# A change to a kernel

A Trainium2 kernel in raw Bass. Each change is traced through the code before it is run; then its result is given, and at the end why.

## The inputs

From the reference program:

~~~python
kernel_name = 'mk_adaln_d1_jaxref_r8_bd6605'
_drawn_inputs = setup_inputs
def setup_inputs(seed: int=0):
    np.random.seed(seed)
    _w = jnp.asarray
    def _L0_attn_setup():
        import jax, jax.numpy as jnp
        import numpy as np
        B, S, HID = (2, 256, 512)
        H, P, N, G, K = (128, 64, 128, 8, 4)
        INTER = H * P
        CONV_DIM = INTER + 2 * G * N
        CHUNK = 128
        EPS = 1e-05
        DT_MIN, DT_MAX = (0.0, 100.0)
        def _segsum(a):
            c = a.shape[-1]
            s = jnp.cumsum(a, axis=-1)
            diff = s[..., :, None] - s[..., None, :]
            mask = jnp.tril(jnp.ones((c, c), dtype=bool))
            return jnp.where(mask, diff, -jnp.inf)
        key = jax.random.key(seed)
        ks = jax.random.split(key, 4)
        proj = INTER + CONV_DIM + H
        return {'x': jax.random.normal(ks[0], (B, S, HID), jnp.float32), 'in_proj_w': jax.random.normal(ks[1], (proj, HID), jnp.float32) * 0.02, 'conv_w': jax.random.normal(ks[2], (CONV_DIM, 1, K), jnp.float32) * 0.2, 'conv_b': jnp.zeros((CONV_DIM,), jnp.float32), 'dt_bias': jnp.ones((H,), jnp.float32), 'A_log': jnp.log(jnp.arange(1, H + 1, dtype=jnp.float32)), 'D': jnp.ones((H,), jnp.float32), 'norm_w': jnp.ones((INTER,), jnp.float32), 'out_proj_w': jax.random.normal(ks[3], (HID, INTER), jnp.float32) * 0.02}
    _L0_attn_in = _L0_attn_setup()
    def _L0_ffn_setup():
        import jax, jax.numpy as jnp
        import numpy as np
        key = jax.random.key(seed)
        k1, k2, k3 = jax.random.split(key, 3)
        d_in, d_out = (512, 512)
        x = jax.random.normal(k1, (8, 128, d_in), dtype=jnp.float32)
        weight = jax.random.normal(k2, (d_out, d_in), dtype=jnp.float32) * (1.0 / np.sqrt(d_in))
        bias = jax.random.uniform(k3, (d_out,), dtype=jnp.float32, minval=-1.0 / np.sqrt(d_in), maxval=1.0 / np.sqrt(d_in))
        return {'x': x, 'weight': weight, 'bias': bias}
    _L0_ffn_in = _L0_ffn_setup()
    _L0_c = _w((lambda *s: np.random.randn(*s).astype(np.float32) * 0.05)(1, 512))
    _L0_wmod = _w((lambda *s: np.random.randn(*s).astype(np.float32) * 0.05)(512, 6 * 512) * 512 ** (-0.5))
    _d = {'L0_attn_x': _L0_attn_in['x'], 'L0_attn_in_proj_w': _L0_attn_in['in_proj_w'], 'L0_attn_conv_w': _L0_attn_in['conv_w'], 'L0_attn_conv_b': _L0_attn_in['conv_b'], 'L0_attn_dt_bias': _L0_attn_in['dt_bias'], 'L0_attn_A_log': _L0_attn_in['A_log'], 'L0_attn_D': _L0_attn_in['D'], 'L0_attn_norm_w': _L0_attn_in['norm_w'], 'L0_attn_out_proj_w': _L0_attn_in['out_proj_w'], 'L0_ffn_weight': _L0_ffn_in['weight'], 'L0_ffn_bias': _L0_ffn_in['bias'], 'L0_c': _L0_c, 'L0_wmod': _L0_wmod}
    _x0 = _d['L0_attn_x']
    _d['L0_attn_x'] = jax.random.normal(jax.random.fold_in(jax.random.key(seed), 1), (1, 1024, 512), dtype=_x0.dtype)
    del _x0
    return _d
def setup_inputs(seed=0):
    import zlib
    import numpy as np
    out = dict(_drawn_inputs(seed))
    spreads = {'L0_attn_conv_b': (0.0, 0.1),
     'L0_attn_dt_bias': (1.0, 0.6),
     'L0_attn_D': (1.0, 0.2),
     'L0_attn_norm_w': (1.0, 0.2)}
    factors = {'L0_attn_A_log': 8.0, 'L0_ffn_bias': 8.0}
    for name, (base, spread) in spreads.items():
        noise = np.random.default_rng([zlib.crc32(name.encode()), seed]).standard_normal(out[name].shape)
        drawn = base * np.exp(spread * noise) if base else spread * noise
        out[name] = jnp.asarray(drawn.astype(out[name].dtype))
    for name, factor in factors.items():
        out[name] = (out[name] * factor).astype(out[name].dtype)
    return out
~~~

## The kernel

This version passes the check below. Parts that the changes do not touch are left out, as marked.

~~~python
from contextlib import ExitStack
import concourse.bass as bass
from concourse import mybir
TOK, HID = 1024, 512
HEADS, HDIM, STATE = 128, 64, 128
GROUPS, TAPS, CHUNK = 8, 4, 128
INTER = HEADS * HDIM
NK = HID // 128
BLOCK = 512
NBLK = INTER // BLOCK
NCT = BLOCK // 128
BH = BLOCK // HDIM
HALF = 512
NZ = HALF // CHUNK
NT = TOK // 128
EPS = 1e-5
UPG = 4
FILLS0, FILLS = 11, 26
SROWS = 16
def adaln_mamba_ffn(nc: bass.Bass, x, w_in, w_out, blk_par, bc_par, dt_bias, a_log, c_col, w_mod,
                    w_ffn, b_ffn, ident_in, never_in, rows_in, cols_in, sel_in, out):
    F, R, BF = mybir.dt.float32, mybir.dt.float32r, mybir.dt.bfloat16
    ALU, ACT = mybir.AluOpType, mybir.ActivationFunctionType
    ctx = ExitStack()
    with ctx:
# ... lines 26 to 34 left out
        xc = sb("xc", [128, NCT, HALF])
        gate = sb("gate", [128, NCT, HALF])
# ... lines 37 to 46 left out
        bt = sb("bt", [128, TOK])
        craw = sb("craw", [128, TOK])
        ct = sb("ct", [128, TOK])
# ... lines 50 to 54 left out
        ident = sb("ident", [128, 128])
# ... lines 56 to 61 left out
        tail = sb("tail", [128, NCT, TAPS - 1])
        bctail = sb("bctail", [128, 2, TAPS - 1])
# ... lines 64 to 70 left out
        bank = [ctx.enter_context(nc.psum_tensor(f"bank{i}", [128, 512], F)) for i in range(8)]
# ... lines 72 to 84 left out
        v_modc, v_dt, v_dtt, v_split, v_dtc = sem("v_modc"), sem("v_dt"), sem("v_dtt"), sem("v_split"), sem("v_link")
# ... lines 86 to 97 left out
        t_gate, t_x, t_bc = sem("t_gate"), sem("t_x"), sem("t_bc")
        t_xt, t_out, t_st, t_ss = sem("t_xt"), sem("t_out"), sem("t_st"), sem("t_ss")
        t_btr, t_cb = sem("t_btr"), sem("t_cb")
        t_diff, t_ea, t_yo, t_yd = sem("t_diff"), sem("t_ea"), sem("t_yo"), sem("t_yd")
        a_w, a_gate, a_tap, a_bctap = sem("a_w"), sem("a_gate"), sem("a_tap"), sem("a_bctap")
        a_silu, a_bcsilu, a_l = sem("a_silu"), sem("a_bcsilu"), sem("a_l")
        a_ea, a_hi, a_sq = sem("a_ea"), sem("a_hi"), sem("a_sq")
        v_conv, v_bcconv, v_tap, v_bclink = sem("v_conv"), sem("v_bcconv"), sem("v_taps"), sem("v_bctaps")
        v_xdt, v_xw, v_prev = sem("v_xdt"), sem("v_xw"), sem("v_prev")
        v_acc, v_accin, v_ss, v_var = sem("v_acc"), sem("v_accin"), sem("v_ss"), sem("v_gvar")
        v_cbm, v_bl, v_m, v_t1, v_t2, v_lo = (sem("v_cbm"), sem("v_bl"), sem("v_m"), sem("v_t1"), sem("v_t2"),
                                              sem("v_lo"))
        p_w, p_dec, p_t3, p_g, p_ss, p_rstd = (sem("p_w"), sem("p_dec"), sem("p_t3"), sem("p_g"), sem("p_ss"),
                                               sem("p_rstd"))
        UNITS = UPG * GROUPS
        def ge(eng, s, value):
            if not (isinstance(value, int) and value <= 0):
                eng.wait_ge(s, value)
        def toks(hf, z=0, n=NZ):
            return slice(hf * HALF + z * CHUNK, hf * HALF + (z + n) * CHUNK)
        def chunk(z):
            return slice(z * CHUNK, (z + 1) * CHUNK)
# ... lines 120 to 126 left out
        CONV_B, SKIP, NORM = TAPS, TAPS + 1, TAPS + 2
        def par(b, j, k):
            i = j * (TAPS + 3) + k
            return bpar[:, b, i:i + 1]
        def bcp(m, k):
            i = m * (TAPS + 1) + k
            return bcpar[:, i:i + 1]
# ... lines 134 to 140 left out
        W_SLOTS = {"x": (wx_hi, wx_lo), "g": (wg_hi, wg_lo), "o": (wo_hi, wo_lo)}
# ... lines 142 to 148 left out
        def fills(g, c, phase, last):
            u, nb, hf = UPG * g + c, 2 * g + c // 2, c % 2
# ... lines 151 to 157 left out
            if phase == 0:
                k0 = 4 if c == 1 else 16
                r = [("x", j, X0 + NCT * (nb + 1) + j, k0 + j, t_x, 4 * (u + 1)) for j in range(NCT)]
                if c == 3:
                    r += [("g", 0, B0 + g + 1, 20, t_gate, 4 * u + 1), ("g", 1, C0 + g + 1, 21, t_gate, 4 * u + 2)]
                return r
            k0 = 8 if c == 1 else 22
            free = [(t_gate, 4 * (u + 1))] * NCT
            if c == 3:
                free[0], free[1] = (t_bc, 4 * (g + 1) + 2), (t_bc, 4 * (g + 1) + 4)
            return [("g", j, NCT * (nb + 1) + j, k0 + j, *free[j]) for j in range(NCT)]
        def filled(g, k):
            return FILLS0 + FILLS * g + k + 1
        def proj_items(c, last):
            if last and c == 3:
                return [[], [], [], []]
            if c == 3:
# ... lines 175 to 180 stand in the diff
            def fill(src, k, g):
                n = FILLS0 + FILLS * g + k
                s = (FILLS0 + k) % 2
                ge(sp, p_w, n - 1)
# ... lines 185 to 187 left out
            def unit_params(nb, hf):
                p = hf
                rsrc = row(rows_d, nb)
                for q in range(4):
                    sp.dma_start(rt[p][32 * q:32 * q + 4, :].bitcast(F), rsrc[q, 0:4, toks(hf)]).then_inc(d_par[p], 16)
                    sp.dma_start(rt[p][32 * q + 12:32 * q + 16, :].bitcast(F), rsrc[q, 4:8, toks(hf)]).then_inc(d_par[p], 16)
                nsrc = row(neg_d[hf], nb)
# ... lines 195 to 197 left out
                wsrc = row(dtw_d, nb)
# ... lines 199 to 209 left out
            def load_mod(v):
                if mods[v] is None:
                    sp.dma_start(bt[:, :], w_mod[v, :, 0:TOK]).then_inc(d_mod[v], 16)
                    sp.dma_start(craw[:, :], w_mod[v, :, TOK:2 * TOK]).then_inc(d_mod[v], 16)
# ... lines 214 to 217 left out
            sp.dma_start(ct[:, 0:HALF], rows_in).then_inc(d_raw, 16)
            sp.dma_start(ct[:, HALF:HALF + 256], cols_in).then_inc(d_raw, 16)
            sp.dma_start(ct[:, HALF + 256:HALF + 384], sel_in).then_inc(d_raw, 16)
# ... lines 221 to 236 left out
            for m in range(2):
                src = flat(g_lo, 2 * m, 2 * m + 2).bitcast(F)
                for f in range(2):
                    for i in range(2):
                        sp.dma_start(neg_d[f, :, :, m, :, i, :].rearrange("b q z s -> (b q) z s"),
                                     src[i:HEADS:2, toks(f)].rearrange("p (z s) -> p z s", z=NZ)).then_inc(d_scr, 16)
# ... lines 243 to 253 left out
            def group(g, last):
                for c in range(UPG):
                    u, nb, hf = UPG * g + c, 2 * g + c // 2, c % 2
# ... lines 257 to 259 left out
                    if hf == 0 and not (last and c == 2):
                        ge(sp, v_lo, 4 * u)
                        sp.dma_start(bpar[:, (c // 2 + 1) % 2, :], row(blk_par, nb + 1)).then_inc(d_bpar, 16)
# ... lines 263 to 277 left out
            sp.dma_start(gate[:, 0, :], b_ffn.broadcast_to((128, HID))).then_inc(d_fin, 16)
            for t in range(NT):
                sp.dma_start((xc if t < 4 else prev)[:, t % 4, :], xt[t, :, :]).then_inc(d_xr[t], 16)
# ... lines 281 to 288 left out
        def _(te):
# ... lines 290 to 295 left out
            def in_proj(b, slots, j, hf):
                hi, lo = slots
                return split_product(bank[b][:, :], lambda k: hi[:, j, k * 128:(k + 1) * 128],
                                     lambda k: lo[:, j, k * 128:(k + 1) * 128],
                                     lambda k: h_hi[:, k, toks(hf)], lambda k: h_lo[:, k, toks(hf)])
            def build_h(s, tile):
                for i in range(2 * NK):
# ... lines 303 to 305 left out
                    ge(te, s["v_h"], i - 3)
                    for z in range(NZ):
                        last = nc.tensor.transpose(bank[i % 4][:, chunk(z)],
                                                   tile(NZ * hf + z)[:, k * 128:(k + 1) * 128], ident[:, :])
                    last.then_inc(s["t_h"], 1)
            def mod_columns(vs, b):
                for v in vs:
                    te.wait_ge(d_mod[v], 32 if v == 3 else 16)
                    for m in range(NK):
                        for k in range(NK):
                            o = k * HID + m * 128
                            if v == 3:
                                wm = (bt if k < 2 else craw)[:, o % TOK:o % TOK + 128]
                            else:
                                wm = (xdt, gate, xc, None, prev, lm)[v][:, k, m * 128:(m + 1) * 128]
# ... lines 321 to 333 stand in the diff
                    return v_bcconv, 4 * gg + j + 1
                return v_conv, 4 * (2 * nb + hf) + j + 1
            te.wait_ge(a_c, 1)
            mod_columns((0, 1), 7)
            te.wait_ge(d_const, 16 * 5)
            build_h(ln_sems[0], lambda t: acc[:, t, :])
            te.wait_ge(p_w, 1)
            for hf in range(2):
                te.wait_ge(ln_sems[0]["v_hlo"], NK * (hf + 1))
                in_proj(4 + hf, W_SLOTS["o"], 0, hf).then_inc(t_dt, 1)
            te.wait_ge(ln_sems[0]["v_h"], 8)
            mod_columns((2, 3, 4, 5), 6)
            for i, item in enumerate(PRO_ITEMS):
                if item[0] == "bc":
# ... lines 348 to 357 stand in the diff
                        for hf in range(2):
                            if w == 1:
                                te.wait_ge(a_dt, 2)
                            for z in range(NZ):
                                last = nc.tensor.transpose(bank[2 + 2 * w + hf][:, chunk(z)],
                                                           src[:, toks(hf, z, 1)], ident[:, :])
                            last.then_inc(t_dtt, 1)
            def out_proj(u, z):
                if z == 0:
                    te.wait_ge(v_lo, 4 * (u + 1))
                    te.wait_ge(a_ea, 4 * (u + 1))
                    te.wait_ge(v_t1, 4 * (u + 1))
                if z == 1:
                    te.wait_ge(v_t2, 4 * (u + 1))
                if z >= 2:
                    te.wait_ge(v_acc, 4 * u + z - 1)
                split_product(bank[4 + z % 2][:, :], lambda k: g_hi[:, k, chunk(z)], lambda k: g_lo[:, k, chunk(z)],
                              lambda k: wo_hi[:, k, :], lambda k: wo_lo[:, k, :], NCT).then_inc(t_out, 1)
            def sum_squares(u):
                te.wait_ge(p_ss, 3 * (u + 1))
                for z in range(NZ):
                    last = nc.tensor.matmul(bank[6][:, z:z + 1], ssq[:, chunk(z)], ones[:, 0:1],
                                            start=True, stop=True)
                last.then_inc(t_ss, 1)
            def unit(g, c, last, first):
                u, nb, hf = UPG * g + c, 2 * g + c // 2, c % 2
                par_ = hf
# ... lines 385 to 393 stand in the diff
                    q, i = h // 2, h % 2
                    if h == 0:
                        te.wait_ge(d_par[par_], 224 * (nb + 1))
                        te.wait_ge(v_xw, sb0 + 3)
                    elif h == 1:
                        te.wait_ge(v_xdt, 4 * (u + 1))
                        if hf == 0:
                            te.wait_ge(v_xw, sb0 + 4)
                    else:
                        te.wait_ge(a_l, 8 * u + h - 1)
# ... lines 404 to 407 left out
                def exp_a(j):
                    if j == 0:
                        ge(te, v_acc, 4 * (u - 1) + 3)
                    else:
# ... lines 412 to 451 stand in the diff
                        if c == 0:
                            te.wait_ge(v_cbm, 2 * g + z + 1)
                        else:
                            te.wait_ge(a_l, 8 * u)
                    else:
                        te.wait_ge(v_xw, sb0 + z - 1)
                    for j in range(NCT):
# ... lines 459 to 479 stand in the diff
                        diff(2 * j + 2)
                        diff(2 * j + 3)
                        exp_a(j + 1)
                    if j == 0:
                        te.wait_ge(v_prev, sb0 + 3)
                        ge(te, v_ss, u)
                        if c == 0:
                            te.wait_ge(v_bl, 2 * g + 1)
                    else:
                        te.wait_ge(v_t1, 4 * u + j)
                    for z in range(1 - hf, NZ):
                        lst = nc.tensor.matmul(bank[6][:, chunk(z)], prev[:, slot(hf, z), j * 128:(j + 1) * 128],
                                               ct[:, toks(hf, z, 1)], start=True, stop=True)
                    lst.then_inc(t_yo, 1)
                    te.wait_ge(v_m, 8 * u + 2 * j + 2)
                    if j == 0:
                        ge(te, v_acc, 4 * u)
                    else:
                        te.wait_ge(v_t2, 4 * u + j)
                    for z in range(NZ):
                        for i in range(2):
                            h = 2 * j + i
                            lst = nc.tensor.matmul(bank[5][64 * i:64 * i + 64, chunk(z)],
                                                   xdt[:, z, h * HDIM:(h + 1) * HDIM], lm[:, h % 4, chunk(z)],
                                                   start=True, stop=True)
                    lst.then_inc(t_yd, 1)
                    for item in items[j]:
                        if item[0] == "bc":
# ... lines 508 to 514 stand in the diff
                    unit(g, c, last, first and c == 0)
            group(0, False, True)
            with te.Fori(1, GROUPS - 1) as g:
                group(g, False, False)
            group(GROUPS - 1, True, False)
            u = UNITS - 1
            for z in range(NZ):
                out_proj(u, z)
                if z == 0:
                    sum_squares(u)
            for v in range(2):
                te.wait_ge(a_gate if v == 0 else a_gate, 4 * UNITS)
                for k in range(NK):
                    te.wait_ge(v_diag, NK * v + k + 1)
                    lst = nc.tensor.matmul(bank[v][:, k * 128:(k + 1) * 128], ones[:, :], lm[:, v, k * 128:(k + 1) * 128],
                                           start=True, stop=True)
                lst.then_inc(t_row, 1)
            te.wait_ge(v_row, 2)
            te.wait_ge(a_l, 8 * UNITS)
            build_h(ln_sems[1], lambda t: (xc if t < 4 else prev)[:, t % 4, :])
            te.wait_ge(a_sign, 1)
            for t in range(NT):
# ... lines 537 to 541 left out
                for k in range(NK):
                    for hi in range(2):
                        lst = nc.tensor.matmul(bank[4 + t % 2][:, :], (h_hi, h_lo)[hi][:, k, t * 128:(t + 1) * 128],
                                               wo_hi[:, k, :], start=(k == 0 and hi == 0),
                                               stop=(k == NK - 1 and hi == 1))
                lst.then_inc(t_ffn, 1)
        @block.scalar
        def _(se):
            act = nc.scalar.activation
            def split_fill(kind, j, n, s, nth):
                se.wait_ge(d_w[s], 16 * nth)
                act(W_SLOTS[kind][0][:, j, :], raw_w[:, s, :], ACT.Copy).then_inc(a_w, 1)
            def unit_fill(f, g):
# ... lines 555 to 561 stand in the diff
                    m, h2 = j // 2, j % 2
                    if j == 0:
# ... lines 564 to 571 stand in the diff
                se.wait_ge(t_x, 4 * v + j + 1)
                if j == 0 and hf == 0:
# ... lines 574 to 581 stand in the diff
                    se.wait_ge(s["v_h"], i + 1)
                    act(h_hi[:, i % NK, toks(i // NK)], yt[:, i % 2, :], ACT.Copy).then_inc(s["a_h"], 1)
            se.wait_ge(d_const, 16 * 5)
            act(small[:, 4:8], small[:, 0:4], ACT.Silu).then_inc(a_c, 1)
            act(small[:, 10:11], small[:, 9:10], ACT.Exp).then_inc(a_c, 1)
            se.wait_ge(d_raw, 48)
            for dst, src in ((rt[0], ct[:, 0:HALF]), (rt[1], ct[:, 0:HALF]), (lh[0], ct[:, HALF:HALF + 256]),
                             (lh[1], ct[:, HALF:HALF + 256]), (sel, ct[:, HALF + 256:HALF + 384]),
                             (ident_b, ident[:, :]), (never, ct[:, TOK - 128:TOK])):
                act(dst[:, :], src, ACT.Copy).then_inc(a_const, 1)
# ... lines 592 to 595 left out
            for hf in range(2):
                se.wait_ge(t_dt, hf + 1)
                act(cbm[:, toks(hf)], bank[4 + hf][:, :], ACT.Identity, bias=small[:, 8:9]).then_inc(a_dt, 1)
# ... lines 599 to 601 left out
            act(flat(ea, 0, 2), flat(ea, 0, 2), ACT.Exp, scale=-1.0).then_inc(a_dt, 1)
            for n in range(3, 7):
                split_fill("x", n - 3, n, n % 2, n // 2 + 1)
            se.wait_ge(v_split, 1)
# ... lines 606 to 612 stand in the diff
                    for z in range(NT):
                        lst = act(ea[:, z // 4, chunk(z % 4)], xw[:, z // 4, chunk(z % 4)], ACT.Exp, scale=-1.0,
                                  bias=xw[:, z // 4, (z % 4 + 1) * 128 - 1:(z % 4 + 1) * 128])
                    lst.then_inc(a_dt, 1)
                    act(flat(g_hi, 0, 2), flat(xw, 0, 2), ACT.Copy).then_inc(a_dt, 1)
                    se.wait_ge(a_dt, 8)
                    act(flat(g_lo, 0, 2), flat(g_hi, 0, 2).bitcast(F), ACT.Copy, scale=-1.0).then_inc(a_dt, 1)
                    se.wait_ge(a_dt, 6)
                    act(flat(wo_hi, 2, 4), flat(yt, 0, 2), ACT.Copy).then_inc(a_dt, 1)
                    act(small[:, 48:56], flat(yt, 0, 2)[:, CHUNK - 1:TOK:CHUNK], ACT.Copy).then_inc(a_dt, 1)
            for n in range(7, FILLS0):
                if n < 9:
                    se.wait_ge(t_bc, 2 * (n - 6))
# ... lines 626 to 628 left out
            def load_part(u, g1, h1, z):
# ... lines 630 to 634 left out
                se.wait_ge(d_pout[s], 16 * 4 * (g1 + 1))
                se.dma_start(part[:, s, :], part_d[NZ * h1 + z]).then_inc(d_pin[s], 16)
            def store_part(u, h1, z):
                se.wait_ge(v_acc, 4 * (u - 1) + z + 1)
                se.dma_start(part_d[NZ * h1 + z], part[:, z % 2, :]).then_inc(d_pout[z % 2], 16)
            def unit(g, c, last, first):
                u, nb, hf = UPG * g + c, 2 * g + c // 2, c % 2
                g1, b1, h1 = part_at(g, c)
# ... lines 643 to 661 stand in the diff
                        elif z < 3:
                            load_part(u, g1, h1, z + 1)
                    for f in todo[z:z + 1] + (todo[4:] if z == 3 else []):
                        unit_fill(f, g)
                if not first and b1 == 0:
                    store_part(u, h1, 3)
                items, n = proj_items(c, last), 0
                nv, hv = (nb, 1) if hf == 0 else (nb + 1, 0)
                pv = (c // 2) if hf == 0 else (c // 2 + 1) % 2
                todo = fills(g, c, 1, last)
                def decay(h):
                    se.wait_ge(t_diff, 8 * u + h + 1)
                    ge(se, t_yd, 4 * u + h // 2 - 1)
                    act(lm[:, h % 4, :], bank[2 + h % 2][:, :], ACT.Exp).then_inc(a_l, 1)
                def exp_a(j):
                    se.wait_ge(t_ea, 4 * u + j + 1)
                    ge(se, p_t3, 4 * u + j - 1)
                    act(ea[:, j % 2, :], bank[4][:, :], ACT.Copy).then_inc(a_ea, 1)
                def split_g(j):
# ... lines 681 to 685 left out
                    act(g_hi[:, j, :], yt[:, j % 2, :], ACT.Copy, scale=par(c // 2, j, NORM)).then_inc(a_hi, 1)
                    if j == 0:
                        ge(se, t_ss, u)
                    else:
                        ge(se, p_ss, 3 * u + j - 1)
# ... lines 691 to 693 left out
                exp_a(0)
                for j in range(NCT):
                    if j < NCT - 1:
                        decay(2 * j + 2)
                        decay(2 * j + 3)
                        exp_a(j + 1)
                    if j >= 1:
                        split_g(j - 1)
# ... lines 702 to 708 stand in the diff
                            se.wait_ge(d_scr, 16 * 19)
                        unit_fill(f, g)
                split_g(NCT - 1)
            def group(g, last, first):
                for c in range(UPG):
                    unit(g, c, last, first and c == 0)
# ... lines 715 to 728 left out
        def _(ve):
# ... lines 730 to 743 left out
            def scale_h(s, scale, shift):
                for i in range(2 * NK):
# ... lines 746 to 750 left out
                    ts(yt[:, i % 2, :], bank[i % 4][:, :], scale(k), shift(k), ALU.mult, ALU.add)\
                        .then_inc(s["v_h"], 1)
                    for n in ([i - 1] if i else []) + ([i] if i == 2 * NK - 1 else []):
                        ve.wait_ge(s["a_h"], n + 1)
# ... lines 755 to 761 stand in the diff
                    dst, tl, w = (bt, craw)[m][:, toks(h2)], bctail[:, m, :], lambda k: bcp(m, k)
                    ve.wait_ge(a_bctap, 4 * gg + j + 1)
                    done, link, n0 = v_bcconv, v_bclink, 14 * gg + BC_TAPS[j]
                else:
                    v, h2 = 2 * nb + hf, hf
# ... lines 767 to 773 stand in the diff
                for r, (at, src, k) in enumerate(steps):
                    if r:
                        ve.wait_ge(link, n0 + r)
                    stt(dst[:, at], src, w(k), dst[:, at], ALU.mult, ALU.add)\
                        .then_inc(done if r == len(steps) - 1 else link, 1)
# ... lines 779 to 781 left out
            vec.tensor_copy(modc[:, 0:NK], bank[7][:, 0:NK]).then_inc(v_modc, 1)
            ts(modc[:, NK:2 * NK], bank[7][:, NK:2 * NK], 1.0, None, ALU.add).then_inc(v_modc, 1)
            ve.wait_ge(v_modc, 2)
# ... lines 785 to 805 left out
            link(stt(ct[:, :], cbm[:, :], 0.0, fp, ALU.max, ALU.add))
            ts(ct[:, :], ct[:, :], 100.0, 0.0, ALU.min, ALU.max).then_inc(v_dt, 1)
            ve.wait_ge(v_dt, 1)
            link(ts(cbm[:, :], ct[:, :], small[:, 10:11], None, ALU.mult))
            ve.wait_ge(p_const, 2)
            for z in range(NT):
                lst = vec.tensor_tensor_scan(fx[:, chunk(z)], ones[:, :], cbm[:, chunk(z)], 0.0, ALU.mult, ALU.add)
            lst.then_inc(v_split, 1)
# ... lines 814 to 820 stand in the diff
            ve.wait_ge(a_dt, 7)
            tt(fp, fe, ct[:, :], ALU.mult).then_inc(v_dt, 1)
            ve.wait_ge(a_dt, 8)
            link(tt(flat(g_hi, 2, 4), fx, flat(g_hi, 0, 2).bitcast(F), ALU.subtract))
# ... lines 825 to 828 left out
            vec.tensor_copy(modc[:, 2 * NK:6 * NK], bank[6][:, 2 * NK:6 * NK]).then_inc(v_modc, 1)
            pro_items(2, 5)
            for w in range(2):
                for hf in range(2):
                    ve.wait_ge(t_dtt, 2 * w + hf + 1)
                    dst = flat(xdt, 0, 4).rearrange("t (b f w z h) -> t f w z b h", b=NBLK, f=2, w=2, z=NZ)
                    vec.tensor_copy(dst[:, hf, w], bank[2 + 2 * w + hf][:, :].rearrange("t (z b h) -> t z b h", z=NZ, b=NBLK))\
                        .then_inc(v_dtt, 1)
            pro_items(5, 8)
            def accumulate(u, g1, b1, h1, z):
                s = z % 2
                ve.wait_ge(t_out, 4 * (u - 1) + z + 1)
                if b1 == 0:
                    ge(ve, d_pout[s], 16 * (4 * g1 + 2 * h1 + z // 2))
                    vec.tensor_copy(part[:, s, :], bank[4 + s][:, :]).then_inc(v_acc, 1)
                    return
                ve.wait_ge(d_pin[s], 16 * (4 * g1 + 2 * h1 + z // 2 + 1))
                tt(part[:, s, :], bank[4 + s][:, :], part[:, s, :], ALU.add).then_inc(v_accin, 1)
                ve.wait_ge(v_accin, 8 * g1 + 4 * h1 + z + 1)
                if z == 0:
                    ve.wait_ge(p_rstd, 2 * g1 + h1 + 1)
                    ve.wait_ge(p_zero, 1)
                o = acc[:, NZ * h1 + z, :]
                stt(o, part[:, s, :], rstd[:, h1, z:z + 1], o, ALU.mult, ALU.add).then_inc(v_acc, 1)
            def group_sums(u, g1, b1, h1):
                ve.wait_ge(t_ss, u)
                if b1 == 0:
                    vec.tensor_copy(ssv[:, h1, :], bank[6][:, 0:NZ]).then_inc(v_ss, 1)
                    return
                tt(ssv[:, h1, :], bank[6][:, 0:NZ], ssv[:, h1, :], ALU.add).then_inc(v_ss, 1)
                ve.wait_ge(v_ss, u)
                ts(rstd[:, h1, :], ssv[:, h1, :], 1.0 / (INTER // GROUPS), EPS, ALU.mult, ALU.add).then_inc(v_var, 1)
# ... lines 861 to 864 left out
            def unit(g, c, last, first):
                u, nb, hf = UPG * g + c, 2 * g + c // 2, c % 2
                g1, b1, h1 = (g - 1, 1, 1) if c == 0 else (g, (c - 1) // 2, (c - 1) % 2)
                sb0 = states_before(nb, hf)
                def new_state(z):
                    ve.wait_ge(t_st, sb0 + z + 1)
                    o = prev[:, slot(hf, z + 1), :]
                    if hf == 0 and z == 0:
                        ge(ve, t_yo, 4 * u)
                        vec.tensor_copy(o, bank[7][:, :]).then_inc(v_prev, 1)
# ... lines 875 to 882 stand in the diff
                        vec.tensor_copy(cbm[:, toks(h2)], bank[2 + h2][:, :]).then_inc(v_cbm, 1)
                    for h2 in range(2):
                        ve.wait_ge(t_btr, 2 * g + h2 + 1)
                        vec.tensor_copy(bt[:, toks(h2)], bank[6 + h2][:, :]).then_inc(v_bl, 1)
                for z in range(NZ):
                    ve.wait_ge(t_xt, 4 * u + z + 1)
                    if z == 0:
                        ve.wait_ge(d_par[hf], 224 * (nb + 1))
                        ge(ve, t_yd, 4 * u)
                        ge(ve, t_st, sb0)
                    if z >= 2:
                        ve.wait_ge(t_st, sb0 + z - 1)
                    src = by_head(bank[2 + z % 2][:, :])
                    tt(by_head(xdt[:, z, :]), src, heads(dtw[:, hf], 0, z), ALU.mult).then_inc(v_xdt, 1)
# ... lines 897 to 907 stand in the diff
                nv, hv = (nb, 1) if hf == 0 else (nb + 1, 0)
                pv = (c // 2) if hf == 0 else (c // 2 + 1) % 2
                def mix(h):
                    ve.wait_ge(a_l, 8 * u + h + 1)
                    if h == 0 and c == 0:
                        ve.wait_ge(v_cbm, 2 * g + 2)
                    tt(lm[:, h % 4, :], lm[:, h % 4, :], cbm[:, toks(hf)], ALU.mult).then_inc(v_m, 1)
                def lower_g(j):
                    ve.wait_ge(a_hi, 4 * u + j + 1)
                    if j == 0:
                        ge(ve, t_out, 4 * u)
                    stt(g_lo[:, j, :], yt[:, j % 2, :], par(c // 2, j, NORM), g_hi[:, j, :].bitcast(F),
# ... lines 920 to 922 left out
                cols = slice(0 if hf else CHUNK, HALF)
                for j in range(NCT):
                    if j < NCT - 1:
# ... lines 926 to 928 left out
                    ge(ve, a_sq, 4 * u + j - 1)
                    ge(ve, v_lo, 4 * u + j - 1)
                    stt(yt[:, j % 2, :], xc[:, j, :], par(c // 2, j, SKIP), bank[5][:, :], ALU.mult, ALU.add)\
                        .then_inc(v_t2, 1)
                    ve.wait_ge(t_yo, 4 * u + j + 1)
                    ve.wait_ge(a_ea, 4 * u + j + 1)
                    tt(ea[:, j % 2, cols], bank[6][:, cols], ea[:, j % 2, cols], ALU.mult).then_inc(v_t1, 1)
# ... lines 936 to 942 stand in the diff
                for c in range(UPG):
                    unit(g, c, last, first and c == 0)
            group(0, False, True)
            with ve.Fori(1, GROUPS - 1) as g:
                group(g, False, False)
            group(GROUPS - 1, True, False)
            group_sums(UNITS, GROUPS - 1, 1, 1)
# ... lines 950 to 974 left out
            normalise(ln_sems[1], lambda t: acc[:, t, :], lambda t: (xc if t < 4 else prev)[:, t % 4, :],
# ... lines 976 to 980 left out
            for t in range(NT):
# ... lines 982 to 985 left out
                tt(o, bank[4 + t % 2][:, :], gate[:, 0, :], ALU.add).then_inc(v_y, 1)
# ... lines 987 to 990 left out
        def _(po):
            tt = nc.gpsimd.tensor_tensor
            def lower(kind, j, s, value):
                po.wait_ge(a_w, value)
                hi, lo = W_SLOTS[kind]
                tt(lo[:, j, :], raw_w[:, s, :], hi[:, j, :].bitcast(F), ALU.subtract).then_inc(p_w, 1)
# ... lines 997 to 1015 left out
            def group_rstd(g1, h1):
                po.wait_ge(v_var, 2 * g1 + h1 + 1)
                tt(rstd[:, h1, :], rstd[:, h1, :], mhalf[:, 0:NZ], ALU.pow).then_inc(p_rstd, 1)
            def unit(g, c, last, first):
                u, nb, hf = UPG * g + c, 2 * g + c // 2, c % 2
                sb0 = states_before(nb, hf)
# ... lines 1022 to 1024 left out
                for z in range(NZ):
                    if z >= 1 - hf and z < NZ - hf:
                        if z == 1 - hf:
                            po.wait_ge(d_par[hf], 224 * (nb + 1))
                            ge(po, t_yo, 4 * u)
                        po.wait_ge(v_prev, sb0 + z)
# ... lines 1031 to 1043 left out
                for j in range(NCT):
                    po.wait_ge(v_t1, 4 * u + j + 1)
                    tt(yt[:, j % 2, cols], yt[:, j % 2, cols], ea[:, j % 2, cols], ALU.add).then_inc(p_t3, 1)
                    po.wait_ge(p_t3, 4 * u + j + 1)
                    po.wait_ge(a_gate, 4 * u + j + 1)
                    tt(yt[:, j % 2, :], yt[:, j % 2, :], gate[:, j, :], ALU.mult).then_inc(p_g, 1)
# ... lines 1050 to 1109 left out
~~~

## The check

Each version is built for the chip and then run in the instruction-level simulator with its race detector on. The run must end, and the outputs must be finite and agree with the reference within bounds. A version can fail by a data race, a semaphore race, a deadlock, NaN or inf, wrong values, a read of memory that it has not written, or a refusal by the build. The simulator fills memory that was never written with NaN and refuses most reads of bytes that still belong to an earlier tile.

## Change 1, to the kernel above

~~~diff
--- before.py
+++ after.py
@@ -175,6 +175,12 @@
                 return [[("bc", 0), ("bc", 1)], [("bc", 2), ("bc", 3), ("x", 0)], [("x", 1), ("x", 2)], [("x", 3)]]
             return [[("x", j)] for j in range(NCT)]
         PRO_ITEMS = [("bc", m) for m in range(4)] + [("x", j) for j in range(NCT)]
+        def gate_bank(c, z):
+            return (c + z) % 2
+        def item_bank(c, i):
+            return (c % 2, (c + 1) % 2, 7, c % 2, (c + 1) % 2, 7, (c + 1) % 2, c % 2)[i]
+        def bank_before(c, i):
+            return next((n for n in range(i - 1, -1, -1) if item_bank(c, n) == item_bank(c, i)), None)
         block = ctx.enter_context(nc.Block())
         @block.sync
         def _(sp):
@@ -321,13 +327,12 @@
                             last = nc.tensor.matmul(bank[b][:, v * NK + m:v * NK + m + 1], wm,
                                                     small[:, 4 + k:5 + k], start=(k == 0), stop=(k == NK - 1))
                 last.then_inc(t_mod, 1)
-            def project(item, i, nb, hf, wait_bank, g_bc):
+            def project(item, b, hf):
                 kind, j = item
-                wait_bank(i)
                 if kind == "bc":
-                    in_proj(i % 2, W_SLOTS["g"], j // 2, j % 2).then_inc(t_bc, 1)
+                    in_proj(b, W_SLOTS["g"], j // 2, j % 2).then_inc(t_bc, 1)
                 else:
-                    in_proj(i % 2, W_SLOTS["x"], j, hf).then_inc(t_x, 1)
+                    in_proj(b, W_SLOTS["x"], j, hf).then_inc(t_x, 1)
             def item_done(item, nb, hf, gg):
                 kind, j = item
                 if kind == "bc":
@@ -348,10 +353,11 @@
                     te.wait_ge(p_w, 2 + item[1] // 2)
                 else:
                     te.wait_ge(p_w, 4 + item[1])
-                def pro_bank(i):
-                    if i >= 2:
-                        te.wait_ge(*item_done(PRO_ITEMS[i - 2], 0, 0, 0))
-                project(item, i, 0, 0, pro_bank, 0)
+                if bank_before(3, i) is not None:
+                    te.wait_ge(*item_done(PRO_ITEMS[bank_before(3, i)], 0, 0, 0))
+                if i == 2:
+                    te.wait_ge(v_modc, 2)
+                project(item, item_bank(3, i), 0)
                 if i == 4:
                     for w, src in enumerate((ct, flat(part, 0, 2))):
                         te.wait_ge(v_dt, 1 + w)
@@ -385,9 +391,12 @@
                 sb0 = states_before(nb, hf)
                 def states(z):
                     te.wait_ge(v_xw, sb0 + z + 1)
-                    ge(te, v_prev, sb0 + z)
-                    if hf == 0 and c == 0 and z == 0:
+                    if z == 0 and c == 0:
                         te.wait_ge(v_bl, 2 * g + 2)
+                    elif z == 0:
+                        te.wait_ge(v_conv, 4 * u + 3)
+                    else:
+                        te.wait_ge(v_prev, sb0 + z)
                     nc.tensor.matmul(bank[7][:, :], bt[:, toks(hf, z, 1)], xw[:, z % 2, :],
                                      start=True, stop=True).then_inc(t_st, 1)
                 def diff(h):
@@ -412,40 +421,31 @@
                         te.wait_ge(a_ea, 4 * u + j)
                     nc.tensor.matmul(bank[4][:, :], sel[32 * j:32 * j + SROWS, :], rt[par_][32 * j:32 * j + SROWS, :],
                                      start=True, stop=True).then_inc(t_ea, 1)
-                for z in range(NZ):
-                    if not first:
-                        if z == 0 and hf == 1:
-                            te.wait_ge(p_w, filled(g, 3 if c == 1 else 15))
-                        out_proj(u - 1, z)
-                        if z == 0:
-                            sum_squares(u - 1)
+                def gate_proj(z):
                     if hf == 0:
                         te.wait_ge(p_w, filled(g, 8 + z) if c == 2 else filled(g, z - 4))
                     if z < 2:
-                        te.wait_ge(v_conv, 4 * u + z + 3)
+                        te.wait_ge(v_conv, 4 * u + (2 if c else 3) if z == 0 else 4 * u + 4)
                     else:
                         te.wait_ge(a_gate, 4 * u + z - 1)
-                    in_proj(z % 2, W_SLOTS["g"], z, hf).then_inc(t_gate, 1)
-                    if z == 0 and c == 0:
-                        te.wait_ge(a_bcsilu, 2 * g + 2)
-                        for h2 in range(2):
-                            if h2 == 0:
-                                ge(te, v_ss, u)
-                            else:
-                                ge(te, v_prev, sb0)
-                            for zz in range(NZ):
-                                lst = nc.tensor.transpose(bank[6 + h2][:, chunk(zz)], bt[:, toks(h2, zz, 1)],
-                                                          ident[:, :])
-                            lst.then_inc(t_btr, 1)
-                        for h2 in range(2):
-                            if h2 == 0:
-                                ge(te, a_l, 8 * u)
-                                if first:
-                                    te.wait_ge(v_dtt, 2)
-                            for zz in range(NZ):
-                                lst = nc.tensor.matmul(bank[2 + h2][:, chunk(zz)], bt[:, toks(h2, zz, 1)],
-                                                       ct[:, toks(h2, zz, 1)], start=True, stop=True)
-                            lst.then_inc(t_cb, 1)
+                    in_proj(gate_bank(c, z), W_SLOTS["g"], z, hf).then_inc(t_gate, 1)
+                def group_bc():
+                    te.wait_ge(a_bcsilu, 2 * g + 2)
+                    ge(te, a_l, 8 * u)
+                    if first:
+                        te.wait_ge(v_dtt, 2)
+                    for h2 in range(2):
+                        for zz in range(NZ):
+                            lst = nc.tensor.matmul(bank[2 + h2][:, chunk(zz)], bt[:, toks(h2, zz, 1)],
+                                                   ct[:, toks(h2, zz, 1)], start=True, stop=True)
+                        lst.then_inc(t_cb, 1)
+                    ge(te, v_t1, 4 * u)
+                    te.wait_ge(v_conv, 4 * u + 2)
+                    for h2 in range(2):
+                        for zz in range(NZ):
+                            lst = nc.tensor.transpose(bank[6 + h2][:, chunk(zz)], bt[:, toks(h2, zz, 1)], ident[:, :])
+                        lst.then_inc(t_btr, 1)
+                def transposes(z):
                     if z == 0:
                         te.wait_ge(a_silu, 4 * (u + 1))
                     if z < 2:
@@ -459,21 +459,38 @@
                         lst = nc.tensor.transpose(bank[2 + z % 2][:, j * 128:(j + 1) * 128], xc[:, j, chunk(z)],
                                                   ident[:, :])
                     lst.then_inc(t_xt, 1)
+                gate_proj(0)
+                gate_proj(1)
+                if c == 0:
+                    group_bc()
+                for z in range(NZ):
+                    if z >= 2:
+                        gate_proj(z)
+                    transposes(z)
+                    if not first:
+                        if z == 0 and hf == 1:
+                            te.wait_ge(p_w, filled(g, 3 if c == 1 else 15))
+                        out_proj(u - 1, z)
+                        if z == 0:
+                            sum_squares(u - 1)
                     if z >= 1:
                         states(z - 1)
                 diff(0)
+                exp_a(0)
                 diff(1)
-                exp_a(0)
                 if hf == 0:
                     states(3)
                 items = proj_items(c, last)
                 order = [it for step in items for it in step]
                 nv, hv = (nb, 1) if hf == 0 else (nb + 1, 0)
                 def bank_free(i):
-                    if i < 2:
+                    before = bank_before(c, i)
+                    if before is not None:
+                        te.wait_ge(*item_done(order[before], nv, hv, g + 1))
+                    elif item_bank(c, i) == 7:
+                        te.wait_ge(v_prev, sb0 + (3 if hf else 4))
+                    else:
                         te.wait_ge(a_gate, 4 * u + 3 + i)
-                    else:
-                        te.wait_ge(*item_done(order[i - 2], nv, hv, g + 1))
                 n = 0
                 for j in range(NCT):
                     if j < NCT - 1:
@@ -508,7 +525,8 @@
                             te.wait_ge(p_w, filled(g, 20 + item[1] // 2))
                         elif hf == 1:
                             te.wait_ge(p_w, filled(g, (4 if c == 1 else 16) + item[1]))
-                        project(item, n, nv, hv, bank_free, g + 1)
+                        bank_free(n)
+                        project(item, item_bank(c, n), hv)
                         n += 1
             def group(g, last, first):
                 for c in range(UPG):
@@ -555,7 +573,7 @@
                 kind, j, _, k, s, value = f
                 ge(se, s, value)
                 split_fill(kind, j, None, (FILLS0 + k) % 2, (FILLS0 + k) // 2 + 1 + FILLS // 2 * g)
-            def tap(item, i, nb, hf, gg, parity, bc_first):
+            def tap(item, b, nb, hf, gg, parity):
                 kind, j = item
                 if kind == "bc":
                     se.wait_ge(t_bc, 4 * gg + j + 1)
@@ -564,8 +582,8 @@
                         se.wait_ge(d_bcpar, 16 * (gg + 1))
                         ge(se, t_st, 14 * gg)
                     if h2 == 0:
-                        act(bctail[:, m, :], bank[i % 2][:, HALF - 3:HALF], ACT.Copy)
-                    act((bt, craw)[m][:, toks(h2)], bank[i % 2][:, :], ACT.Identity, bias=bcp(m, CONV_B),
+                        act(bctail[:, m, :], bank[b][:, HALF - 3:HALF], ACT.Copy)
+                    act((bt, craw)[m][:, toks(h2)], bank[b][:, :], ACT.Identity, bias=bcp(m, CONV_B),
                         scale=bcp(m, TAPS - 1)).then_inc(a_bctap, 1)
                     return
                 v = 2 * nb + hf
@@ -574,8 +592,8 @@
                     se.wait_ge(d_bpar, 16 * (nb + 1))
                 ge(se, v_t2, 4 * (v - 1) + j + 1)
                 if hf == 0:
-                    act(tail[:, j, :], bank[i % 2][:, HALF - 3:HALF], ACT.Copy)
-                act(xc[:, j, :], bank[i % 2][:, :], ACT.Identity, bias=par(parity, j, CONV_B),
+                    act(tail[:, j, :], bank[b][:, HALF - 3:HALF], ACT.Copy)
+                act(xc[:, j, :], bank[b][:, :], ACT.Identity, bias=par(parity, j, CONV_B),
                     scale=par(parity, j, TAPS - 1)).then_inc(a_tap, 1)
             def split_h(s):
                 for i in range(2 * NK):
@@ -606,7 +624,7 @@
             act(flat(part, 0, 2), flat(yt, 0, 2), ACT.Ln).then_inc(a_dt, 1)
             se.wait_ge(t_mod, 2)
             for i, item in enumerate(PRO_ITEMS):
-                tap(item, i, 0, 0, 0, 0, True)
+                tap(item, item_bank(3, i), 0, 0, 0, 0)
                 if i == 1:
                     se.wait_ge(v_split, 2)
                     act(flat(yt, 0, 2), flat(xw, 0, 2), ACT.Exp).then_inc(a_dt, 1)
@@ -643,19 +661,20 @@
                 if not first and b1 == 1:
                     load_part(u, g1, h1, 0)
                     load_part(u, g1, h1, 1)
-                for j in range(NCT):
-                    se.wait_ge(v_conv, 4 * u + j + 1)
-                    act(xc[:, j, :], xc[:, j, :], ACT.Silu).then_inc(a_silu, 1)
                 if c == 0:
                     se.wait_ge(v_bcconv, 4 * (g + 1))
                     act(bt[:, :], bt[:, :], ACT.Silu).then_inc(a_bcsilu, 1)
-                    ge(se, t_yo, 4 * u)
-                    act(ct[:, :], craw[:, :], ACT.Silu).then_inc(a_bcsilu, 1)
+                for j in range(NCT):
+                    if c == 0 and j == NCT - 1:
+                        ge(se, t_yo, 4 * u)
+                        act(ct[:, :], craw[:, :], ACT.Silu).then_inc(a_bcsilu, 1)
+                    se.wait_ge(v_conv, 4 * u + j + 1)
+                    act(xc[:, j, :], xc[:, j, :], ACT.Silu).then_inc(a_silu, 1)
                 todo = fills(g, c, 0, last)
                 for z in range(NZ):
                     se.wait_ge(t_gate, 4 * u + z + 1)
                     ge(se, p_g, 4 * (u - 1) + z + 1)
-                    act(gate[:, z, :], bank[z % 2][:, :], ACT.Silu).then_inc(a_gate, 1)
+                    act(gate[:, z, :], bank[gate_bank(c, z)][:, :], ACT.Silu).then_inc(a_gate, 1)
                     if not first and z >= 1:
                         if b1 == 0:
                             store_part(u, h1, z - 1)
@@ -702,7 +721,7 @@
                     for item in items[j]:
                         if item[0] == "x" and item[1] == 0 and hv == 0:
                             ge(se, d_bpar, 16 * (nv + 1))
-                        tap(item, n, nv, hv, g + 1, pv, False)
+                        tap(item, item_bank(c, n), nv, hv, g + 1, pv)
                         n += 1
                     for f in todo[j:j + 1]:
                         if first and j == 0:
@@ -755,7 +774,7 @@
                         ve.wait_ge(s["v_h"], n + 1)
                         o = (slice(None), n % NK, toks(n // NK))
                         tt(h_lo[o], yt[:, n % 2, :], h_hi[o].bitcast(F), ALU.subtract).then_inc(s["v_hlo"], 1)
-            def conv(item, i, nb, hf, gg, parity):
+            def conv(item, b, nb, hf, gg, parity):
                 kind, j = item
                 if kind == "bc":
                     m, h2 = j // 2, j % 2
@@ -767,7 +786,7 @@
                     dst, tl, w = xc[:, j, :], tail[:, j, :], lambda k: par(parity, j, k)
                     ve.wait_ge(a_tap, 4 * v + j + 1)
                     done, link, n0 = v_conv, v_tap, taps_before(nb, hf, j)
-                ps = bank[i % 2]
+                ps = bank[b]
                 steps = [(slice(3 - k, HALF), ps[:, 0:HALF - 3 + k], k) for k in (2, 1, 0)]
                 if h2:
                     steps += [(slice(0, 3 - k), tl[:, k:3], k) for k in (2, 1, 0)]
@@ -814,7 +833,7 @@
             ve.wait_ge(v_split, 2)
             def pro_items(lo, hi):
                 for i in range(lo, hi):
-                    conv(PRO_ITEMS[i], i, 0, 0, 0, 0)
+                    conv(PRO_ITEMS[i], item_bank(3, i), 0, 0, 0, 0)
             ve.wait_ge(d_bpar, 16)
             ve.wait_ge(d_bcpar, 16)
             pro_items(0, 2)
@@ -875,8 +894,6 @@
                     else:
                         ve.wait_ge(p_dec, 3 * u + z + hf)
                         tt(o, bank[7][:, :], o, ALU.add).then_inc(v_prev, 1)
-                if not first:
-                    group_sums(u, g1, b1, h1)
                 if c == 0:
                     for h2 in range(2):
                         ve.wait_ge(t_cb, 2 * g + h2 + 1)
@@ -897,11 +914,11 @@
                     if hf == 0 or z < 3:
                         tt(by_head(xw[:, z % 2, :]), src, heads(dtw[:, hf], 1, z), ALU.mult).then_inc(v_xw, 1)
                     if z >= 1:
-                        if not first:
-                            accumulate(u, g1, b1, h1, z - 1)
                         new_state(z - 1)
-                if not first:
-                    accumulate(u, g1, b1, h1, 3)
+                    if not first:
+                        if z == 0:
+                            group_sums(u, g1, b1, h1)
+                        accumulate(u, g1, b1, h1, z)
                 if hf == 0:
                     new_state(3)
                 items, n = proj_items(c, last), 0
@@ -936,7 +953,7 @@
                     if j >= 1:
                         lower_g(j - 1)
                     for item in items[j]:
-                        conv(item, n, nv, hv, g + 1, pv)
+                        conv(item, item_bank(c, n), nv, hv, g + 1, pv)
                         n += 1
                 lower_g(NCT - 1)
             def group(g, last, first):
~~~

### Trace

1. Hunks in order.
- Adds `gate_bank`, `item_bank`, `bank_before`: projections rotate over banks 0, 1 and 7.
- `project` takes a bank. The prologue waits by `bank_before`, plus `v_modc` 2 at `i == 2`.
- `states(0)` waits on `v_bl` 2g+2 or `v_conv` 4u+3; later trips wait on `v_prev`.
- The unit's head is cut into `gate_proj`, `group_bc`, `transposes`. In `group_bc` the C·B products (banks 2, 3) come first, then the bt transposes (banks 6, 7) behind `v_t1` and `v_conv`.
- New head order: two gates, `group_bc`, then per z: gate, transposes, `out_proj`, `sum_squares`, states. `exp_a(0)` moves before `diff(1)`; `bank_free` is rewritten.
- Scalar: `tap` takes a bank; the silu order changes; gates read `gate_bank`.
- Vector: `conv` takes a bank; `group_sums` moves from the head of the unit into z == 0, after xdt/xw; `accumulate` moves after `new_state`.

2. Bank rotation, c = 3: items bc0..3, x0..3 take banks 1,0,7,1,0,7,0,1. Next comes c = 0 with gates in 0,1,0,1. Bank 0 last held x2, done at `v_conv` 4u+3, and gate 0 waits for exactly that. Bank 1 last held x3, and gate 1 waits 4u+4. For c = 0 going to c = 1: x0..x3 take 0,1,7,0; gates take 1,0,1,0. Gate 0 waits 4u+2 (x1, bank 1), gate 1 waits 4u+4 (x3, bank 0). These close.

3. `bank_free`: item 0 in bank c%2 follows gate z = 2, wait `a_gate` 4u+3. Item 1 follows gate z = 3, wait 4u+4. Item 2 in bank 7 waits `v_prev` at sb0+4 (hf 0) or sb0+3 (hf 1), which is every state of the unit. Items 3 to 7 at c = 3 wait for items 0, 1, 2, 4, 3. All match the table.

4. Does bank 7 come back safely? For c = 1..3, x2 is the last projection there, and `te.wait_ge(v_conv, 4 * u + 3)` covers it. For c = 0 the last is x1 (index 5), covered by `te.wait_ge(v_conv, 4 * u + 2)` in `group_bc`; then `states(0)` waits `v_bl` 2g+2, both copies out of 6 and 7. Ordered.

5. Prologue: item 2 in bank 7 follows `mod_columns((0, 1), 7)`, whose two readers increment `v_modc` to 2, and that is waited. Items 3..7 wait for items 0, 1, 2, 4, 3. Banks 0 and 1 are free after `v_h` 8. Vector runs `pro_items(0, 2)`, `(2, 5)`, `(5, 8)` in order, so no cycle appears.

6. Scalar silu order: could PE wait on `a_bcsilu` 2g+2 while scalar waits on PE? Scalar needs `v_bcconv` 4(g+1), then `v_conv` 4u+1..3, then `t_yo` 4u, all produced by unit u-1. PE needs only gates 0 and 1 before `group_bc`, which need `v_conv` up to 4u+4. Vector's convs lie in unit u-1 as well. No cycle.

7. Bank 6, the bank whose removed waits matter. Old order at c = 0: `sum_squares(u - 1)` first wrote columns 0:4; then `ge(te, v_ss, u)` held the bt transposes until `group_sums` had read them. That wait is removed, and the order is reversed: bt transposes into bank 6 first, `sum_squares` after. What keeps the earlier content safe? `ge(te, v_t1, 4 * u)` covers unit u-1's reads of the yo products. So entry to `group_bc` closes.

8. Exit from `group_bc`: is the copy `vec.tensor_copy(bt[:, toks(h2)], bank[6 + h2][:, :]).then_inc(v_bl, 1)` finished before `sum_squares` writes `bank[6][:, z:z + 1]`? Take g = 1, c = 0, u = 4. PE issues `group_bc`, with `t_btr` reaching 3 and 4. Then at z = 0 `transposes(0)` waits `a_silu` 20 and `v_cbm` 2g+z+1 = 3. Then `out_proj(3, 0)` waits `v_lo` 16, `a_ea` 16, `v_t1` 16. `sum_squares(3)` waits `p_ss` 12. The matmuls write columns 0..3 of bank 6.

9. Do any of these imply `v_bl` 3? Vector at c = 0 runs: wait `t_cb` 3, cbm copy (`v_cbm` 3); wait `t_cb` 4, cbm copy (`v_cbm` 4); wait `t_btr` 3, copy out of bank 6 (`v_bl` 3). `v_cbm` 3 comes two copies ahead of the bank 6 copy. `v_lo`, `a_ea`, `v_t1` 16 are counts of unit 3. `a_silu` 20 rests on `v_conv` 20, produced in unit 3's items, and on silus that need `t_yo` 16. None follows `v_bl` 3.

10. Could `p_ss` 12 imply it? The Pool lines that increment `p_ss` are left out. The count is of unit 3's squares, while the bank 6 copy opens Vector's unit 4. Scalar's `split_g` already waits on 3u+j-1 within the same unit, so the printed lines put these sums with unit 3. Nothing shown ties the last to `v_bl`.

11. Do later waits come too late? `states(0)` waits `v_bl` 2g+2 = 4, but it is issued at z = 1, after `sum_squares(u - 1)` at z = 0. The `v_bl` 2g+1 wait at j == 0 comes later still. Vector's moved `group_sums` orders its own read behind `t_ss`, not the PE write behind the bt copy. So PE's write of bank 6 and Vector's read of it are unordered: the same partitions, the same bytes (columns 0..3). The Trainium skill's PSUM page says a TensorE write and a VectorE access of one bank and quadrant must be kept apart by semaphore, and that the chip does not arbitrate.

12. Does timing hide it? PE has four transposes and a 12-matmul `out_proj` in between, while Vector has about two copies, so the values may well come out right. The detector looks at ordering, and none exists. In group 0 `first` skips `sum_squares` at c = 0, so the fault first appears at g = 1 and recurs in every later group.

13. Remaining places. `exp_a(0)` before `diff(1)` keeps `v_acc` 4(u-1)+3, so bank 4's z = 2 read is done. Vector z = 1: `new_state(0)` needs `t_st` from `states(0)`, which PE issues after `out_proj(u-1, 1)`; that needs only `v_t2`. `out_proj` z = 2 needs `accumulate` 0, already run by then. No deadlock. C·B reads bt before Vector overwrites it, because `t_cb` is waited first.

14. Weighing: rotation, prologue and liveness hold. The one missing edge is `v_bl` 2g+1 before `sum_squares` at c = 0, present on every schedule from the second group on. Forecast: the race detector reports a data race on bank 6 between the matmuls of `sum_squares` and the bt copy.

Verdict before the run: it fails with a data race (chance of passing: 8 in 100).

### Result

The version failed with a data race.

~~~text
PsumBankConflict: PSUM bank conflict (core 0): PE WRITE(bank6) and the earlier DVE READ(bank6) both use PSUM bank 6, partitions 0-31, and nothing orders them: the earlier instruction is DVE instruction #343 and engine PE is only synchronized with DVE instructions through #341.
Prior Instruction I-7904 : DVE TensorCopy wait:S[t_btr]>=R[DVE_tmp_7895] out=[dt.float32@bt_set:[[1024, 128], [1, 512]]] in=[dt.float32@bank6_set:[[512, 128], [1, 512]]]  update:S[v_bl]++1
Current Instruction I-2530 :  PE Matmult wait:S[p_ss]>=R[PE_tmp_2527] out=[dt.float32@bank6_set:[[512, 128], [1, 1]]] in=[dt.float32@ones_set:[[128, 128], [1, 1]], dt.float32@ssq_set:[[512, 128], [1, 128]]] start_tensor_calc=True stop_tensor_calc=True tile_size=(128, 128) tile_position=(0, 0) 
~~~

## Trying a fix

Steps 8 to 11 found this. I-7904 is the copy that increments v_bl to 2g+1; I-2530, waiting on p_ss, is sum_squares(u - 1) at c == 0. DVE #341 fits the first v_cbm copy, two before #343. That matmul needs v_bl 2g+1.

~~~diff
--- before.py
+++ after.py
@@ -473,4 +473,6 @@
                         out_proj(u - 1, z)
                         if z == 0:
+                            if c == 0:
+                                te.wait_ge(v_bl, 2 * g + 1)
                             sum_squares(u - 1)
                     if z >= 1:
~~~

The added wait puts the column writes after Vector's copy out of bank 6. Both inputs of that copy, t_cb and t_btr, are raised in group_bc before z == 0, and Vector reaches it before waiting on t_xt or t_ss, so no cycle forms. The count 2g+1 follows one copy per half and group. For c != 0 the v_t1 wait in out_proj covers bank 6. A second fault in the reordered head, or in left-out lines, remains the main risk. Chance of passing: 85 in 100.

The patched version passed the check.

The run confirms the cause and shows no second fault behind it; the patched version was not run on a chip. The patch cures the fault: the added wait orders the column sums behind the bank 6 copy. It gives up the freedom of `sum_squares(u - 1)`, and of what PE issues behind it, to run ahead of that copy at `c == 0`; the change's new order stays whole.

## Why change 1 failed

The deciding rule is on the Trainium skill's PSUM page: a TensorE write and a VectorE access of one bank and quadrant must be ordered by a semaphore. In the kernel before, `sum_squares` ran ahead of the transposes, and these waited `ge(te, v_ss, u)`.

On a chip, overlap raises `PSUM_COLLISION` and spoils the read, and an early write also replaces columns of `bt`; whether timing would make them overlap is not run.

The trace in hindsight. The forecast was right. Steps 8 and 9 decided it: they set the counts that PE waits on beside `v_bl` 3 and found none that follows the copy.

Step 10 rests on left-out Pool lines; the message settles it, since the matmul waits on `p_ss` and the copy is still unordered. In step 12 the "12-matmul" count rests on the left-out `split_product`, and the timing remark is not run. The patched version, with one wait added, settles in the simulator the doubts closed in steps 2 to 6 and 13: bank rotation, bank 7, silu order and deadlock.

To carry over. When a change reverses the order of two users of one PSUM bank and quadrant, drop no wait until each new neighbour pair is checked: the later writer must be ordered after the earlier user's copy-out, for example by a wait on the count that this copy increments or on one that is reached only after it. The count of an earlier copy on the same engine does not do that.
